# GRU layer pipeline rebalanced: projection evacuation moved to ScalarE, block turnover split in halves, history layout transposed, product slots widened

A Trainium2 kernel in raw Bass, reviewed for correctness before it was run.

## The reference

~~~python
import numpy as np
import jax
import jax.numpy as jnp
def _softmax(x, axis=-1):
    return jax.nn.softmax(x, axis=axis)
def _gelu(x):
    return jax.nn.gelu(x, approximate=True)
def _silu(x):
    return jax.nn.silu(x)
def _sigmoid(x):
    return jax.nn.sigmoid(x)
def _layernorm(x, axis=-1, eps=1e-05):
    m = jnp.mean(x, axis=axis, keepdims=True)
    v = jnp.var(x, axis=axis, keepdims=True)
    return (x - m) / jnp.sqrt(v + eps)
def _scatter_add(tgt, idx, src, axis=0):
    return tgt.at[idx].add(src)
def _segment_sum(src, seg, n):
    return jax.ops.segment_sum(src, seg, n)
kernel_name = 'mk_cond_resid_d2_seqx_r2_6880ef'
def setup_inputs(seed: int=0):
    np.random.seed(seed)
    _w = jnp.asarray
    def _rec_inputs():
        import jax
        import jax.numpy as jnp
        _rk = jax.random.key(seed)
        x = -0.000125 + 0.9999 * jax.random.normal(jax.random.fold_in(_rk, 1), (2, 2048, 512), jnp.float32)
        _lenS = 2048 - jax.random.randint(jax.random.fold_in(_rk, 7), (2,), 0, max(1, 2048 // 4) + 1, jnp.int32)
        _lenS2 = 2048 - jax.random.randint(jax.random.fold_in(_rk, 8), (2,), 0, max(1, 2048 // 4) + 1, jnp.int32)
        cond_1024 = 0.00782532 + 1.00527 * jax.random.normal(jax.random.fold_in(_rk, 11), (2, 512), jnp.float32)
        return (x, cond_1024)
    x, cond_1024 = _rec_inputs()
    def _L0_cond_setup():
        import jax, jax.numpy as jnp
        import numpy as np
        INV_SQRT2 = 0.7071067811865476
        key = jax.random.key(seed)
        k1, k2, k3, k4 = jax.random.split(key, 4)
        B, N, d = (8, 2048, 512)
        scale = 1.0 / np.sqrt(d)
        return {'v': jax.random.normal(k1, (B, N, d), dtype=jnp.float32), 'q_pool': jax.random.normal(k2, (B, d), dtype=jnp.float32), 'W1': jax.random.normal(k3, (d, d), dtype=jnp.float32) * scale, 'b1': jnp.zeros((d,), dtype=jnp.float32), 'W2': jax.random.normal(k4, (d, d), dtype=jnp.float32) * scale, 'b2': jnp.zeros((d,), dtype=jnp.float32)}
    _L0_cond_all = _L0_cond_setup()
    _L0_cond_in = {k: v for k, v in _L0_cond_all.items() if k in ('W1', 'b1', 'W2', 'b2')}
    del _L0_cond_all
    def _L1_cond_setup():
        import jax, jax.numpy as jnp
        import numpy as np
        B, T, D_IN, V_IN, E = (64, 128, 512, 512, 512)
        key = jax.random.key(seed)
        ks = jax.random.split(key, 16)
        s = 0.01
        return {'video': jax.random.normal(ks[0], (B, V_IN), jnp.float32), 'seq': jax.random.normal(ks[1], (B, T, D_IN), jnp.float32), 'W_z': jax.random.normal(ks[2], (D_IN, E), jnp.float32) * s, 'U_z': jax.random.normal(ks[3], (E, E), jnp.float32) * s, 'C_z': jax.random.normal(ks[4], (V_IN, E), jnp.float32) * s, 'b_z': jnp.zeros((E,), jnp.float32), 'W_r': jax.random.normal(ks[5], (D_IN, E), jnp.float32) * s, 'U_r': jax.random.normal(ks[6], (E, E), jnp.float32) * s, 'C_r': jax.random.normal(ks[7], (V_IN, E), jnp.float32) * s, 'b_r': jnp.zeros((E,), jnp.float32), 'W': jax.random.normal(ks[8], (D_IN, E), jnp.float32) * s, 'U': jax.random.normal(ks[9], (E, E), jnp.float32) * s, 'C': jax.random.normal(ks[10], (V_IN, E), jnp.float32) * s, 'b': jnp.zeros((E,), jnp.float32)}
    _L1_cond_all = _L1_cond_setup()
    _L1_cond_in = {k: v for k, v in _L1_cond_all.items() if k in ('W_z', 'U_z', 'C_z', 'b_z', 'W_r', 'U_r', 'C_r', 'b_r', 'W', 'U', 'C', 'b')}
    del _L1_cond_all
    return {'x': x, 'cond_1024': cond_1024, 'L0_cond_W1': _L0_cond_in['W1'], 'L0_cond_b1': _L0_cond_in['b1'], 'L0_cond_W2': _L0_cond_in['W2'], 'L0_cond_b2': _L0_cond_in['b2'], 'L1_cond_W_z': _L1_cond_in['W_z'], 'L1_cond_U_z': _L1_cond_in['U_z'], 'L1_cond_C_z': _L1_cond_in['C_z'], 'L1_cond_b_z': _L1_cond_in['b_z'], 'L1_cond_W_r': _L1_cond_in['W_r'], 'L1_cond_U_r': _L1_cond_in['U_r'], 'L1_cond_C_r': _L1_cond_in['C_r'], 'L1_cond_b_r': _L1_cond_in['b_r'], 'L1_cond_W': _L1_cond_in['W'], 'L1_cond_U': _L1_cond_in['U'], 'L1_cond_C': _L1_cond_in['C'], 'L1_cond_b': _L1_cond_in['b']}
def reference(x, cond_1024, L0_cond_W1, L0_cond_b1, L0_cond_W2, L0_cond_b2, L1_cond_W_z, L1_cond_U_z, L1_cond_C_z, L1_cond_b_z, L1_cond_W_r, L1_cond_U_r, L1_cond_C_r, L1_cond_b_r, L1_cond_W, L1_cond_U, L1_cond_C, L1_cond_b):
    import jax
    import jax.numpy as jnp
    def _L0_cond_ref(v, q_pool, W1, b1, W2, b2):
        import jax, jax.numpy as jnp
        import numpy as np
        INV_SQRT2 = 0.7071067811865476
        B, N, d = v.shape
        h = jax.nn.silu(q_pool @ W1.T + b1)
        gate = jax.nn.sigmoid(h @ W2.T + b2)[:, None, :]
        levels = int(np.log2(N))
        a = v
        details = []
        for _ in range(levels):
            e, o = (a[:, 0::2], a[:, 1::2])
            details.append((e - o) * INV_SQRT2)
            a = (e + o) * INV_SQRT2
        a = a * gate
        for dc in reversed(details):
            dc = dc * gate
            e = (a + dc) * INV_SQRT2
            o = (a - dc) * INV_SQRT2
            n = e.shape[1]
            a = jnp.stack([e, o], axis=2).reshape(B, 2 * n, d)
        return v + a
    def _L1_cond_ref(video, seq, W_z, U_z, C_z, b_z, W_r, U_r, C_r, b_r, W, U, C, b):
        import jax, jax.numpy as jnp
        import numpy as np
        B, T, D_IN, V_IN, E = (64, 128, 512, 512, 512)
        vz = video @ C_z + b_z
        vr = video @ C_r + b_r
        vh = video @ C + b
        xz = jnp.einsum('btd,de->bte', seq, W_z)
        xr = jnp.einsum('btd,de->bte', seq, W_r)
        xh = jnp.einsum('btd,de->bte', seq, W)
        def step(h, xs):
            xzt, xrt, xht = xs
            z = jax.nn.sigmoid(xzt + h @ U_z + vz)
            r = jax.nn.sigmoid(xrt + h @ U_r + vr)
            hh = jnp.tanh(xht + r * h @ U + vh)
            h_new = (1.0 - z) * h + z * hh
            return (h_new, h_new)
        h0 = jnp.zeros((seq.shape[0], U.shape[0]), seq.dtype)
        xs = (jnp.swapaxes(xz, 0, 1), jnp.swapaxes(xr, 0, 1), jnp.swapaxes(xh, 0, 1))
        _, out_t = jax.lax.scan(step, h0, xs)
        return jnp.swapaxes(out_t, 0, 1)
    x = x + _L0_cond_ref(x, cond_1024, L0_cond_W1, L0_cond_b1, L0_cond_W2, L0_cond_b2)
    x = x + _L1_cond_ref(cond_1024, x, L1_cond_W_z, L1_cond_U_z, L1_cond_C_z, L1_cond_b_z, L1_cond_W_r, L1_cond_U_r, L1_cond_C_r, L1_cond_b_r, L1_cond_W, L1_cond_U, L1_cond_C, L1_cond_b)
    return x
_drawn_inputs = setup_inputs
def setup_inputs(seed=0):
    import zlib
    import numpy as np
    out = dict(_drawn_inputs(seed))
    spreads = {'L0_cond_b1': (0.0, 0.8),
     'L0_cond_b2': (0.0, 0.8),
     'L1_cond_b_z': (0.0, 0.8),
     'L1_cond_b_r': (0.0, 2.0),
     'L1_cond_b': (0.0, 0.285)}
    factors = {'L1_cond_U_z': 8.0,
     'L1_cond_C_z': 5.675,
     'L1_cond_W_r': 8.0,
     'L1_cond_U_r': 44.177,
     'L1_cond_C_r': 8.0,
     'L1_cond_U': 5.69}
    for name, (base, spread) in spreads.items():
        noise = np.random.default_rng([zlib.crc32(name.encode()), seed]).standard_normal(out[name].shape)
        drawn = base * np.exp(spread * noise) if base else spread * noise
        out[name] = jnp.asarray(drawn.astype(out[name].dtype))
    for name, factor in factors.items():
        out[name] = (out[name] * factor).astype(out[name].dtype)
    return out
~~~

## The kernel before

This version passed the check below.

~~~python
from contextlib import ExitStack
import concourse.bass as bass
from concourse import mybir
ALU = mybir.AluOpType
ACT = mybir.ActivationFunctionType
F32 = mybir.dt.float32
F16 = mybir.dt.float16
I32 = mybir.dt.int32
AX_X = mybir.AxisListType.X
RMAX = bass.bass_isa.ReduceOp.max
P = 128
R, Z, H = 0, 1, 2
H_SCALE = 2.0 ** 13
EXP_MASK = 0x7F800000
def gru_kernel(nc, x, cond, W1, b1, W2, b2, W_z, U_z, C_z, b_z, W_r, U_r, C_r, b_r, W, U, C, b, out):
    B, T, D = x.shape
    K = D // P
    S = K * B
    HC = K // 2
    HS = S // 2
    TB = P // B
    NB = T // TB
    G = 3
    GM = G * K
    PARTS = 2
    ADDENDS = (2 * PARTS + 1, 2 * PARTS + 1, PARTS + 1)
    WIDE = 32
    SLOT = WIDE + B
    KEEP, NEW = 0, PARTS
    BODY = TB // GM
    TURN = TB - GM * BODY
    assert BODY > K and TURN >= 3
    with ExitStack() as ctx:
        def sb(name, shape, dt=F32):
            return ctx.enter_context(nc.sbuf_tensor(name, shape, dt))
        def psum(name):
            return ctx.enter_context(nc.psum_tensor(name, [P, 512], F32))
        ident = sb("ident", [P, P])
        w_in = sb("w_in", [P, GM, K, P])
        w_stage = sb("w_stage", [P, K, P])
        u_raw = sb("u_raw", [P, G, K, D])
        u_part = sb("u_part", [P, G, PARTS, K, D], F16)
        c_in = sb("c_in", [P, G, K, D])
        mlp_w = sb("mlp_w", [P, 2, K, D])
        mlp_wT = sb("mlp_wT", [P, 2, K, D])
        condT = sb("condT", [P, K, B])
        bias_in = sb("bias_in", [P, 5, K])
        mlp_pre = sb("mlp_pre", [P, 2, S])
        mlp_tanh = sb("mlp_tanh", [P, 2, S])
        mlp_sig = sb("mlp_sig", [P, 2, S])
        hidden = sb("hidden", [P, S])
        gate2 = sb("gate2", [P, S])
        v_raw = sb("v_raw", [P, G, S])
        v_bias = sb("v_bias", [P, GM, B])
        u_max = sb("u_max", [P, G])
        u_all = sb("u_all", [P, G])
        u_lim = sb("u_lim", [P, G])
        u_pow = sb("u_pow", [P, G])
        u_inv = sb("u_inv", [P, G])
        u_scale = sb("u_scale", [P, G])
        pre_scale = sb("pre_scale", [P, G])
        tanh_scale = sb("tanh_scale", [P, G])
        x_tok = sb("x_tok", [P, D])
        y_next = sb("y_next", [P, S, TB])
        y_cur = sb("y_cur", [P, S, TB])
        xp = sb("xp", [P, GM, 2 * TB, B])
        hist = sb("hist", [P, 2 * TB, S])
        oT = sb("oT", [P, S, TB])
        o_tok = sb("o_tok", [P, D])
        h_cur = sb("h_cur", [P, S])
        h_part = sb("h_part", [P, K, 2 * PARTS, B], F16)
        rh = sb("rh", [P, S])
        rh_part = sb("rh_part", [P, K, PARTS, B], F16)
        th_z = sb("th_z", [P, S])
        z_keep = sb("z_keep", [P, S])
        keep = sb("keep", [P, S])
        z_mul = sb("z_mul", [P, S])
        zn = sb("zn", [P, S])
        ps_z, ps_x, ps_o, ps_p = (psum(f"ps_{n}") for n in ("z", "x", "o", "p"))
        pair_r, pair_h = (ctx.enter_context(nc.psum_tensor(f"pair_{n}", [P, 2, 512], F32)) for n in "rh")
        ps_r, ps_h = ([pair[:, hf, :] for hf in range(2)] for pair in (pair_r, pair_h))
        SUM, TANH = 256, 384
        def cols(bank, g, m0, m1):
            slots = bank[:, SLOT * m0:SLOT * m1].rearrange("p (m c) -> p m c", c=SLOT)
            return slots[:, :, SLOT - ADDENDS[g] * B:SLOT].rearrange("p m (a b) -> p m a b", b=B)
        names = ("ld_misc ld_mlp ld_u ld_c ld_w ident_zero ident_ok "
                 "mlp_tr mlp_ev mlp1_mm mlp1_pre mlp1_th mlp1_sig mlp1_h mlp2_mm mlp2_pre mlp2_th mlp2_sig gate_ok "
                 "v_mm v_raw_ok v_ok umax_ok uall_ok upow scale_ok uhi u_ok w_ok "
                 "x_in x_tr y_ok y_copied proj0_mm proj0_ok wst_in proj_mm o_sum o_tr o_ev out_st "
                 "seed0 h0_ready r0_mm r1_mm z_mm z_keep h_ok h0_mm h1_mm r0_sum r1_sum z_sum h0_sum h1_sum r0_th r1_th z_th h0_th h1_th "
                 "rh32_0 rh32_1 rh0 rh1 keep_ok zn0 zn1 hs0 hs1 copied")
        s = {n: ctx.enter_context(nc.semaphore("s_" + n)) for n in names.split()}
        block = ctx.enter_context(nc.Block())
        chunked = lambda w: w.rearrange("(c p) n -> p c n", p=P)
        kb = lambda a: a.rearrange("p (k b) -> p k b", b=B)
        UG, WG, CG = (U_r, U_z, U), (W_r, W_z, W), (C_r, C_z, C)
        half = (slice(0, HS), slice(HS, S))
        BYTES = 16 * B
        @block.sync
        def _(sp):
            xb = [x[bb].rearrange("(n t) d -> n t d", t=TB) for bb in range(B)]
            ob = [out[bb].rearrange("(n t) d -> n t d", t=TB) for bb in range(B)]
            def load_x(n):
                for bb in range(B):
                    sp.dma_start(x_tok[bb * TB:(bb + 1) * TB, :], xb[bb][n]).then_inc(s["x_in"], 16)
            def store_out(n):
                for bb in range(B):
                    sp.dma_start(ob[bb][n], o_tok[bb * TB:(bb + 1) * TB, :]).then_inc(s["out_st"], 16)
            for n, w in enumerate((W1, W2)):
                sp.dma_start(mlp_w[:, n], chunked(w)).then_inc(s["ld_mlp"], 16)
            for k in range(K):
                sp.dma_start(condT[:, k, :], cond[:, k * P:(k + 1) * P].rearrange("b p -> p b"),
                             allow_slow_non_contiguous=True).then_inc(s["ld_misc"], 16)
            for n, v in enumerate((b1, b2, b_r, b_z, b)):
                sp.dma_start(bias_in[:, n, :], v.rearrange("(c p) -> p c", p=P),
                             allow_slow_non_contiguous=True).then_inc(s["ld_misc"], 16)
            load_x(0)
            for n, w in enumerate(UG):
                sp.dma_start(u_raw[:, n], chunked(w)).then_inc(s["ld_u"], 16)
            for n, w in enumerate(WG):
                for m in range(K):
                    sp.dma_start(w_in[:, n * K + m], chunked(w)[:, :, m * P:(m + 1) * P]).then_inc(s["ld_w"], 16)
            for n, w in enumerate(CG):
                sp.dma_start(c_in[:, n], chunked(w)).then_inc(s["ld_c"], 16)
            sp.wait_ge(s["x_tr"], 1)
            load_x(1)
            sp.wait_ge(s["w_ok"], G)
            with sp.Fori(0, NB) as n:
                sp.wait_ge(s["x_tr"], sp.snap(n + 2))
                load_x(sp.snap((n + 2) % NB))
                sp.wait_ge(s["o_ev"], sp.snap(n + 1))
                store_out(sp.snap((n + (NB - 1)) % NB))
                with sp.Fori(0, GM) as i:
                    sp.wait_ge(s["proj_mm"], sp.snap(n * GM + i + 1))
                    sp.dma_start(w_stage[:, :, :], w_in[:, i]).then_inc(s["wst_in"], 16)
            sp.wait_ge(s["o_ev"], NB + 1)
            store_out(NB - 1)
            sp.wait_ge(s["x_in"], BYTES * (NB + 2))
            sp.wait_ge(s["out_st"], BYTES * (NB + 2))
        @block.gpsimd
        def _(pool):
            nc.gpsimd.memset(ident[:, :], 0.0).then_inc(s["ident_zero"], 1)
            pool.wait_ge(s["ident_zero"], 1)
            nc.gpsimd.affine_select(out=ident[:, :], in_=ident[:, :], compare_op=ALU.not_equal, fill=1.0,
                                    base=0, pattern=[[-1, P]], channel_multiplier=1).then_inc(s["ident_ok"], 1)
            nc.gpsimd.memset(h_cur[:, :], 0.0)
            nc.gpsimd.memset(hist[:, TB:2 * TB, :], 0.0)
            nc.gpsimd.memset(y_cur[:, :, :], 0.0)
            nc.gpsimd.memset(h_part[:, 0:HC], 0.0).then_inc(s["hs0"], 1)
            nc.gpsimd.memset(h_part[:, HC:K], 0.0).then_inc(s["hs1"], 1)
            nc.gpsimd.memset(xp[:, :, TB:2 * TB, :], 0.0).then_inc(s["h0_ready"], 1)
            pool.wait_ge(s["umax_ok"], G)
            nc.gpsimd.partition_all_reduce(u_all[:, :], u_max[:, :], P, RMAX).then_inc(s["uall_ok"], 1)
        @block.tensor
        def _(pe):
            pe.wait_ge(s["ident_ok"], 1)
            def transpose_block(bank, src):
                for c in range(K):
                    last = nc.tensor.transpose(bank[:, c * P:(c + 1) * P], src(c), ident[:, :])
                return last
            pe.wait_ge(s["ld_mlp"], 16 * 2)
            for n in range(2):
                for ki in range(K):
                    i = n * K + ki
                    if i >= 2:
                        pe.wait_ge(s["mlp_ev"], i - 1)
                    transpose_block((ps_x, ps_p)[i % 2],
                                    lambda c: mlp_w[:, n, c, ki * P:(ki + 1) * P]).then_inc(s["mlp_tr"], 1)
            pe.wait_ge(s["ld_misc"], 16 * (5 + K))
            pe.wait_ge(s["mlp_ev"], 2 * K)
            def small_product(bank, col, weight, rhs):
                for m in range(K):
                    for k in range(K):
                        last = nc.tensor.matmul(bank[:, col + m * B:col + (m + 1) * B], weight[:, k, m * P:(m + 1) * P],
                                                rhs[:, k, :], start=(k == 0), stop=(k == K - 1))
                return last
            small_product(ps_o, 0, mlp_wT[:, 0], condT).then_inc(s["mlp1_mm"], 1)
            pe.wait_ge(s["mlp1_h"], 1)
            small_product(ps_o, 0, mlp_wT[:, 1], kb(hidden[:, :])).then_inc(s["mlp2_mm"], 1)
            pe.wait_ge(s["x_in"], BYTES)
            transpose_block(ps_x, lambda c: x_tok[:, c * P:(c + 1) * P]).then_inc(s["x_tr"], 1)
            def projection(bank, col, weight, k):
                return nc.tensor.matmul(bank[:, col:col + P], weight[:, k, :],
                                        y_next[:, k * B:(k + 1) * B, :].rearrange("p b t -> p (b t)"),
                                        start=(k == 0), stop=(k == K - 1))
            pe.wait_ge(s["w_ok"], G)
            pe.wait_ge(s["y_ok"], 1)
            pe.wait_ge(s["gate_ok"], 1)
            for g, bank in enumerate((ps_x, ps_o, ps_p)):
                for m in range(K):
                    for k in range(K):
                        last = projection(bank, m * P, w_in[:, g * K + m], k)
                last.then_inc(s["proj0_mm"], 1)
            pe.wait_ge(s["ld_c"], 16 * G)
            for g in range(G):
                last = small_product(ps_z, g * S, c_in[:, g], condT)
            last.then_inc(s["v_mm"], 1)
            pe.wait_ge(s["u_ok"], G)
            pe.wait_ge(s["seed0"], G)
            pe.wait_ge(s["h0_ready"], 1)
            def tile_product(bank, m, g, gm, k, parts, first):
                n = (ADDENDS[g] - 1) * B
                moving = parts[:, k, :, :].rearrange("p a b -> p (a b)").unsqueeze(1).broadcast_to([P, WIDE // n, n])
                for part in range(PARTS):
                    last = nc.tensor.matmul(bank[:, SLOT * m:SLOT * m + WIDE].rearrange("p (r n) -> p r n", n=n),
                                            u_part[:, g, part, k, gm * P:(gm + 1) * P], moving,
                                            start=first and part == 0, stop=False, skip_group_check=True)
                return last
            def staggered(banks, g, parts, src, name, t1):
                def product(mh, m, kh):
                    for k in range(kh * HC, (kh + 1) * HC):
                        last = tile_product(banks[mh], m, g, mh * HC + m, k, parts, k == 0 and m == 0)
                    return last
                pe.wait_ge(s[src + "0"], t1)
                for m in range(HC):
                    product(0, m, 0)
                product(1, 0, 0)
                pe.wait_ge(s[src + "1"], t1)
                for m in range(HC):
                    last = product(0, m, 1)
                last.then_inc(s[name + "0_mm"], 1)
                for m in range(1, HC):
                    product(1, m, 0)
                for m in range(HC):
                    last = product(1, m, 1)
                last.then_inc(s[name + "1_mm"], 1)
            def steps(t0, count, proj=None, turn=None):
                for u in range(count):
                    t1 = pe.snap(t0 + (u + 1))
                    staggered(ps_r, R, h_part, "hs", "r", t1)
                    for m in range(K):
                        for k in range(K):
                            last = tile_product(ps_z, m, Z, m, k, h_part, k == 0 and m == 0)
                    last.then_inc(s["z_mm"], 1)
                    staggered(ps_h, H, rh_part, "rh", "h", t1)
                    if proj is not None:
                        if u == 0:
                            pe.wait_ge(s["wst_in"], proj[0])
                            pe.wait_ge(s["y_ok"], proj[1])
                        if u < K:
                            last = projection(ps_p, 0, w_stage, u)
                        if u == K - 1:
                            last.then_inc(s["proj_mm"], 1)
                    if turn is not None and u == 0:
                        pe.wait_ge(s["x_in"], turn[0])
                        transpose_block(ps_x, lambda c: x_tok[:, c * P:(c + 1) * P]).then_inc(s["x_tr"], 1)
                    if turn is not None and u == 1:
                        put_out(turn[1])
            def put_out(nb):
                pe.wait_ge(s["o_sum"], nb)
                transpose_block(ps_o, lambda c: oT[:, c * B:(c + 1) * B, :].rearrange("p b t -> p (b t)"))\
                    .then_inc(s["o_tr"], 1)
            with nc.Fori(0, NB, engines=[mybir.EngineType.PE], hint_back_edge=True) as n:
                nb = pe.snap(n + 1)
                steps(pe.snap(n * TB), TURN, turn=(pe.snap(n * BYTES + 2 * BYTES), nb))
                y_count = pe.snap(n + 2)
                with pe.Fori(0, GM) as i:
                    steps(pe.snap(n * TB + i * BODY + TURN), BODY, proj=(pe.snap((n * GM + i + 1) * 16), y_count))
            put_out(NB + 1)
        @block.scalar
        def _(act):
            A = nc.scalar.activation
            act.sem_inc(s["out_st"], BYTES)
            for n, nm in enumerate(("mlp1", "mlp2")):
                act.wait_ge(s[nm + "_pre"], 1)
                A(mlp_tanh[:, n, :], mlp_pre[:, n, :], ACT.Tanh, scale=0.5).then_inc(s[nm + "_th"], 1)
            act.wait_ge(s["scale_ok"], 1)
            for g in range(G):
                A(u_part[:, g, 0], u_raw[:, g], ACT.Copy, scale=u_scale[:, g:g + 1]).then_inc(s["uhi"], 1)
            def seed(banks, g, at):
                src = xp[:, g * K:(g + 1) * K, at, :]
                if g == Z:
                    return A(cols(banks, Z, 0, K)[:, :, ADDENDS[Z] - 1, :], src, ACT.Copy)
                to = banks[:, :, 0:SLOT * HC].rearrange("p h (m c) -> p h m c", c=SLOT)
                return A(to[:, :, :, WIDE:SLOT], src.rearrange("p (h m) b -> p h m b", h=2), ACT.Copy)
            act.wait_ge(s["h0_ready"], 1)
            act.wait_ge(s["proj0_ok"], 2 * G)
            for g, banks in ((R, pair_r), (Z, ps_z), (H, pair_h)):
                seed(banks, g, 0).then_inc(s["seed0"], 1)
            scale_reg = [act.alloc_register(f"tanh_scale_{g}") for g in range(G)]
            for g in range(G):
                act.reg_load(scale_reg[g], tanh_scale[0:1, g:g + 1].bitcast(I32))
            def tanh(to, bank, g, n, wait, t1, done):
                act.wait_ge(s[wait], t1)
                A(to, bank[:, SUM:SUM + n], ACT.Tanh, scale=scale_reg[g]).then_inc(s[done], 1)
            def steps(t0, count, ring, turn=None):
                for u in range(count):
                    t1 = act.snap(t0 + (u + 1))
                    prv = act.snap(ring + (u - 1) if u else (ring + (2 * TB - 1)) % (2 * TB))
                    nxt = act.snap(ring + (u + 1) if u < count - 1 else (ring + count) % (2 * TB))
                    for hf in range(2):
                        tanh(ps_r[hf][:, TANH:TANH + HS], ps_r[hf], R, HS, f"r{hf}_sum", t1, f"r{hf}_th")
                    A(hist[:, prv, :], h_cur[:, :], ACT.Copy)
                    tanh(th_z[:, :], ps_z, Z, S, "z_sum", t1, "z_th")
                    seed(pair_r, R, nxt)
                    act.wait_ge(s["z_th"], t1)
                    A(z_keep[:, :], th_z[:, :], ACT.Copy, scale=-0.5, bias=0.5).then_inc(s["z_keep"], 1)
                    A(z_mul[:, :], th_z[:, :], ACT.Copy, scale=H_SCALE / 2, bias=H_SCALE / 2)
                    tanh(ps_h[0][:, TANH:TANH + HS], ps_h[0], H, HS, "h0_sum", t1, "h0_th")
                    seed(ps_z, Z, nxt)
                    tanh(ps_h[1][:, TANH:TANH + HS], ps_h[1], H, HS, "h1_sum", t1, "h1_th")
                    act.wait_ge(s["zn1"], t1)
                    seed(pair_h, H, nxt)
                    if turn is not None and u == 1:
                        act.wait_ge(s["o_sum"], turn)
                        A(y_cur[:, :, :], y_next[:, :, :], ACT.Copy).then_inc(s["y_copied"], 1)
                    if turn is not None and u == 2:
                        put_out(turn)
            def put_out(nb):
                act.wait_ge(s["o_tr"], nb)
                act.wait_ge(s["out_st"], nb * BYTES if isinstance(nb, int) else act.snap(nb * BYTES))
                A(o_tok[:, :], ps_o[:, :], ACT.Copy).then_inc(s["o_ev"], 1)
            with act.Fori(0, NB) as n:
                steps(act.snap(n * TB), TURN, act.snap((n % 2) * TB), act.snap(n + 1))
                with act.Fori(0, GM) as i:
                    steps(act.snap(n * TB + i * BODY + TURN), BODY, act.snap((n % 2) * TB + i * BODY + TURN))
            act.wait_ge(s["h_ok"], T)
            A(hist[:, (T - 1) % (2 * TB), :], h_cur[:, :], ACT.Copy).then_inc(s["copied"], 1)
            put_out(NB + 1)
        @block.vector
        def _(dve):
            V = nc.vector
            for i in range(2 * K):
                dve.wait_ge(s["mlp_tr"], i + 1)
                V.tensor_copy(mlp_wT[:, i // K, i % K, :], (ps_x, ps_p)[i % 2][:, :]).then_inc(s["mlp_ev"], 1)
            dve.wait_ge(s["ld_misc"], 16 * (5 + K))
            def bcast(v):
                return v.unsqueeze(2).broadcast_to([P, K, B])
            def mlp_layer(n):
                nm = ("mlp1", "mlp2")[n]
                dve.wait_ge(s[nm + "_mm"], 1)
                V.tensor_tensor(kb(mlp_pre[:, n, :]), kb(ps_o[:, 0:S]), bcast(bias_in[:, n, :]),
                                ALU.add).then_inc(s[nm + "_pre"], 1)
                dve.wait_ge(s[nm + "_th"], 1)
                V.tensor_scalar(mlp_sig[:, n, :], mlp_tanh[:, n, :], 0.5, 0.5, ALU.mult, ALU.add).then_inc(s[nm + "_sig"], 1)
                dve.wait_ge(s[nm + "_sig"], 1)
                if n == 0:
                    dve.wait_ge(s["mlp1_pre"], 1)
                    V.tensor_tensor(hidden[:, :], mlp_pre[:, 0, :], mlp_sig[:, 0, :], ALU.mult).then_inc(s["mlp1_h"], 1)
                else:
                    V.tensor_scalar(gate2[:, :], mlp_sig[:, 1, :], 2.0, None, ALU.add).then_inc(s["gate_ok"], 1)
            dve.wait_ge(s["ld_u"], 16 * G)
            for g in range(G):
                V.tensor_reduce(u_max[:, g:g + 1], u_raw[:, g].rearrange("p k n -> p (k n)"), AX_X, ALU.max,
                                apply_absolute_value=True).then_inc(s["umax_ok"], 1)
            mlp_layer(0)
            dve.wait_ge(s["uall_ok"], 1)
            V.tensor_scalar(u_lim[:, :], u_all[:, :], 1e-20, 1e20, ALU.max, ALU.min).then_inc(s["upow"], 1)
            dve.wait_ge(s["upow"], 1)
            V.tensor_scalar(u_pow[:, :].bitcast(I32), u_lim[:, :].bitcast(I32), EXP_MASK, None,
                            ALU.bitwise_and).then_inc(s["upow"], 1)
            dve.wait_ge(s["upow"], 2)
            V.tensor_scalar(u_inv[:, :].bitcast(I32), u_pow[:, :].bitcast(I32), EXP_MASK, None,
                            ALU.bitwise_xor).then_inc(s["upow"], 1)
            for g in range(G):
                V.tensor_scalar(tanh_scale[:, g:g + 1], u_pow[:, g:g + 1], 2.0 ** -28, None, ALU.mult)
            dve.wait_ge(s["upow"], 3)
            for g in range(G):
                V.tensor_scalar(pre_scale[:, g:g + 1], u_inv[:, g:g + 1], 2.0 ** (27 if g == H else 26), None, ALU.mult)
            V.tensor_scalar(u_scale[:, :], u_inv[:, :], 2.0 ** 13, None, ALU.mult).then_inc(s["scale_ok"], 1)
            dve.wait_ge(s["ld_w"], 16 * GM)
            dve.wait_ge(s["scale_ok"], 1)
            for g in range(G):
                wg = w_in[:, g * K:(g + 1) * K].rearrange("p m k n -> p (m k n)")
                V.tensor_scalar(wg, wg, pre_scale[:, g:g + 1], None, ALU.mult).then_inc(s["w_ok"], 1)
            mlp_layer(1)
            dve.wait_ge(s["gate_ok"], 1)
            def make_y(nb):
                dve.wait_ge(s["x_tr"], nb)
                V.tensor_tensor(y_next[:, :, :], ps_x[:, :].rearrange("p (c t) -> p c t", t=TB),
                                gate2[:, :].unsqueeze(2).broadcast_to([P, S, TB]), ALU.mult).then_inc(s["y_ok"], 1)
            make_y(1)
            for g in range(G):
                dve.wait_ge(s["uhi"], g + 1)
                flat = lambda a: a.rearrange("p k n -> p (k n)")
                V.scalar_tensor_tensor(flat(u_part[:, g, 1]), flat(u_raw[:, g]), u_scale[:, g:g + 1],
                                       flat(u_part[:, g, 0]), ALU.mult, ALU.subtract).then_inc(s["u_ok"], 1)
            dve.wait_ge(s["v_mm"], 1)
            for g in range(G):
                last = V.tensor_tensor(kb(v_raw[:, g, :]), kb(ps_z[:, g * S:(g + 1) * S]), bcast(bias_in[:, 2 + g, :]), ALU.add)
            last.then_inc(s["v_raw_ok"], 1)
            dve.wait_ge(s["v_raw_ok"], 1)
            for g in range(G):
                last = V.tensor_scalar(v_bias[:, g * K:(g + 1) * K, :], kb(v_raw[:, g, :]), pre_scale[:, g:g + 1], None, ALU.mult)
            last.then_inc(s["v_ok"], 1)
            dve.wait_ge(s["v_ok"], 1)
            for g, bank in enumerate((ps_x, ps_o, ps_p)):
                dve.wait_ge(s["proj0_mm"], g + 1)
                src = bank[:, :].rearrange("p (m b t) -> p m t b", b=B, t=TB)
                for bb in range(B):
                    V.tensor_tensor(xp[:, g * K:(g + 1) * K, 0:TB, bb], src[:, :, :, bb],
                                    v_bias[:, g * K:(g + 1) * K, bb:bb + 1].broadcast_to([P, K, TB]),
                                    ALU.add).then_inc(s["proj0_ok"], 1)
            dve.wait_ge(s["h0_ready"], 1)
            dve.sem_inc(s["proj_mm"], 1)
            def total(bank, g, m, done):
                return V.tensor_reduce(bank[:, SUM:SUM + m * B].rearrange("p (m b) -> p m b", b=B),
                                       cols(bank, g, 0, m).rearrange("p m a b -> p m b a"), AX_X, ALU.add).then_inc(s[done], 1)
            def step(t1):
                kc = (slice(0, HC), slice(HC, K))
                def gated_high(hf):
                    dve.wait_ge(s[f"r{hf}_th"], t1)
                    V.scalar_tensor_tensor(rh_part[:, kc[hf], 0, :], kb(ps_r[hf][:, TANH:TANH + HS]), 1.0,
                                           kb(h_cur[:, half[hf]]), ALU.add, ALU.mult)
                def gated_full(hf):
                    V.scalar_tensor_tensor(rh[:, half[hf]], ps_r[hf][:, TANH:TANH + HS], 1.0, h_cur[:, half[hf]],
                                           ALU.add, ALU.mult).then_inc(s[f"rh32_{hf}"], 1)
                def gated_low(hf):
                    dve.wait_ge(s[f"rh32_{hf}"], t1)
                    V.tensor_tensor(rh_part[:, kc[hf], 1, :], kb(rh[:, half[hf]]), rh_part[:, kc[hf], 0, :],
                                    ALU.subtract).then_inc(s[f"rh{hf}"], 1)
                for hf in range(2):
                    dve.wait_ge(s[f"r{hf}_mm"], t1)
                    total(ps_r[hf], R, HC, f"r{hf}_sum")
                for hf in range(2):
                    gated_high(hf)
                    gated_full(hf)
                    gated_low(hf)
                dve.wait_ge(s["z_mm"], t1)
                total(ps_z, Z, K, "z_sum")
                dve.wait_ge(s["h0_mm"], t1)
                total(ps_h[0], H, HC, "h0_sum")
                dve.wait_ge(s["z_keep"], t1)
                V.tensor_tensor(h_part[:, :, KEEP, :], kb(z_keep[:, :]), kb(h_cur[:, :]), ALU.mult)
                V.tensor_tensor(keep[:, :], z_keep[:, :], h_cur[:, :], ALU.mult).then_inc(s["keep_ok"], 1)
                def keep_low():
                    dve.wait_ge(s["keep_ok"], t1)
                    V.tensor_tensor(h_part[:, :, KEEP + 1, :], kb(keep[:, :]), h_part[:, :, KEEP, :], ALU.subtract)
                def new_high(hf):
                    dve.wait_ge(s[f"h{hf}_th"], t1)
                    V.tensor_tensor(h_part[:, kc[hf], NEW, :], kb(z_mul[:, half[hf]]),
                                    kb(ps_h[hf][:, TANH:TANH + HS]), ALU.mult)
                def new_full(hf):
                    V.tensor_tensor(zn[:, half[hf]], z_mul[:, half[hf]], ps_h[hf][:, TANH:TANH + HS],
                                    ALU.mult).then_inc(s[f"zn{hf}"], 1)
                def new_low(hf):
                    dve.wait_ge(s[f"zn{hf}"], t1)
                    V.tensor_tensor(h_part[:, kc[hf], NEW + 1, :], kb(zn[:, half[hf]]), h_part[:, kc[hf], NEW, :],
                                    ALU.subtract).then_inc(s[f"hs{hf}"], 1)
                dve.wait_ge(s["h1_mm"], t1)
                total(ps_h[1], H, HC, "h1_sum")
                new_high(0)
                new_full(0)
                keep_low()
                new_low(0)
                new_high(1)
                new_full(1)
                new_low(1)
                V.tensor_tensor(h_cur[:, :], keep[:, :], zn[:, :], ALU.add).then_inc(s["h_ok"], 1)
            def store_projection(count, i, ring):
                dve.wait_ge(s["proj_mm"], count)
                V.tensor_tensor(xp[:, i, bass.ds(ring, TB), :].rearrange("p t b -> p b t"),
                                ps_p[:, 0:P].rearrange("p (b t) -> p b t", t=TB),
                                v_bias[:, i, :].unsqueeze(2).broadcast_to([P, B, TB]), ALU.add)
            def make_out(ring):
                V.scalar_tensor_tensor(oT[:, :, :], hist[:, bass.ds(ring, TB), :].rearrange("p t c -> p c t"), 1.0 / H_SCALE,
                                       y_cur[:, :, :], ALU.mult, ALU.add).then_inc(s["o_sum"], 1)
            def steps(t0, count, proj=None, turn=None):
                for u in range(count):
                    step(dve.snap(t0 + (u + 1)))
                    if proj is not None and u == K - 1:
                        store_projection(*proj)
                    if turn is not None and u == 0:
                        make_out(turn[0])
                    if turn is not None and u == 2:
                        dve.wait_ge(s["y_copied"], turn[1])
                        make_y(turn[2])
            with dve.Fori(0, NB) as n:
                other = dve.snap(((n + 1) % 2) * TB)
                steps(dve.snap(n * TB), TURN, turn=(other, dve.snap(n + 1), dve.snap(n + 2)))
                with dve.Fori(0, GM) as i:
                    steps(dve.snap(n * TB + i * BODY + TURN), BODY, proj=(dve.snap(n * GM + i + 2), i, other))
            dve.wait_ge(s["copied"], 1)
            make_out((NB - 1) % 2 * TB)
_INS = ["x", "cond_1024", "L0_cond_W1", "L0_cond_b1", "L0_cond_W2", "L0_cond_b2",
        "L1_cond_W_z", "L1_cond_U_z", "L1_cond_C_z", "L1_cond_b_z",
        "L1_cond_W_r", "L1_cond_U_r", "L1_cond_C_r", "L1_cond_b_r",
        "L1_cond_W", "L1_cond_U", "L1_cond_C", "L1_cond_b"]
def kernel(**inputs):
    import numpy as _np
    import concourse.bacc as _bacc
    from concourse import mybir as _mybir
    from concourse.bass_utils import run_bass_kernel_spmd as _run
    nc = _bacc.Bacc("TRN2", target_bir_lowering=False, num_devices=1)
    arrays, args = {}, []
    for name in _INS:
        a = _np.ascontiguousarray(inputs[name])
        arrays[f"in_{name}"] = a
        args.append(nc.dram_tensor(f"in_{name}", a.shape, _mybir.dt.from_np(a.dtype), kind="ExternalInput").ap())
    shape = inputs["x"].shape
    args.append(nc.dram_tensor("out_dram", shape, _mybir.dt.float32, kind="ExternalOutput").ap())
    gru_kernel(nc, *args)
    r = _run(nc, [arrays], core_ids=[0])
    return r.results[0]["out_dram"]
~~~

## The change

The change takes work off VectorE, which sits on the recurrent critical path. ScalarE now adds the bias and evacuates each next-block projection. The output sum, the copy of `y` and the making of the next `y` are split into halves spread over the four turn steps. `hist` is stored channel-major so that the output sum reads contiguous runs. Product slots grow to 48 columns, the last matmul of each bank writes only the replica that is read, and output stores move behind the weight staging loop.

~~~diff
--- before.py
+++ after.py
@@ -23,9 +23,9 @@
     G = 3
     GM = G * K
     PARTS = 2
     ADDENDS = (2 * PARTS + 1, 2 * PARTS + 1, PARTS + 1)
-    WIDE = 32
+    WIDE = 48
     SLOT = WIDE + B
     KEEP, NEW = 0, PARTS
     BODY = TB // GM
     TURN = TB - GM * BODY
@@ -63,9 +63,9 @@
         x_tok = sb("x_tok", [P, D])
         y_next = sb("y_next", [P, S, TB])
         y_cur = sb("y_cur", [P, S, TB])
         xp = sb("xp", [P, GM, 2 * TB, B])
-        hist = sb("hist", [P, 2 * TB, S])
+        hist = sb("hist", [P, S, 2 * TB])
         oT = sb("oT", [P, S, TB])
         o_tok = sb("o_tok", [P, D])
         h_cur = sb("h_cur", [P, S])
         h_part = sb("h_part", [P, K, 2 * PARTS, B], F16)
@@ -85,9 +85,9 @@
             return slots[:, :, SLOT - ADDENDS[g] * B:SLOT].rearrange("p m (a b) -> p m a b", b=B)
         names = ("ld_misc ld_mlp ld_u ld_c ld_w ident_zero ident_ok "
                  "mlp_tr mlp_ev mlp1_mm mlp1_pre mlp1_th mlp1_sig mlp1_h mlp2_mm mlp2_pre mlp2_th mlp2_sig gate_ok "
                  "v_mm v_raw_ok v_ok umax_ok uall_ok upow scale_ok uhi u_ok w_ok "
-                 "x_in x_tr y_ok y_copied proj0_mm proj0_ok wst_in proj_mm o_sum o_tr o_ev out_st "
+                 "x_in x_tr y_ok y_copied proj0_mm proj0_ok wst_in proj_mm xp_ok o_sum o_tr o_ev out_st "
                  "seed0 h0_ready r0_mm r1_mm z_mm z_keep h_ok h0_mm h1_mm r0_sum r1_sum z_sum h0_sum h1_sum r0_th r1_th z_th h0_th h1_th "
                  "rh32_0 rh32_1 rh0 rh1 keep_ok zn0 zn1 hs0 hs1 copied")
         s = {n: ctx.enter_context(nc.semaphore("s_" + n)) for n in names.split()}
         block = ctx.enter_context(nc.Block())
@@ -127,13 +127,13 @@
             sp.wait_ge(s["w_ok"], G)
             with sp.Fori(0, NB) as n:
                 sp.wait_ge(s["x_tr"], sp.snap(n + 2))
                 load_x(sp.snap((n + 2) % NB))
-                sp.wait_ge(s["o_ev"], sp.snap(n + 1))
-                store_out(sp.snap((n + (NB - 1)) % NB))
                 with sp.Fori(0, GM) as i:
                     sp.wait_ge(s["proj_mm"], sp.snap(n * GM + i + 1))
                     sp.dma_start(w_stage[:, :, :], w_in[:, i]).then_inc(s["wst_in"], 16)
+                sp.wait_ge(s["o_ev"], sp.snap(n + 1))
+                store_out(sp.snap((n + (NB - 1)) % NB))
             sp.wait_ge(s["o_ev"], NB + 1)
             store_out(NB - 1)
             sp.wait_ge(s["x_in"], BYTES * (NB + 2))
             sp.wait_ge(s["out_st"], BYTES * (NB + 2))
@@ -143,9 +143,9 @@
             pool.wait_ge(s["ident_zero"], 1)
             nc.gpsimd.affine_select(out=ident[:, :], in_=ident[:, :], compare_op=ALU.not_equal, fill=1.0,
                                     base=0, pattern=[[-1, P]], channel_multiplier=1).then_inc(s["ident_ok"], 1)
             nc.gpsimd.memset(h_cur[:, :], 0.0)
-            nc.gpsimd.memset(hist[:, TB:2 * TB, :], 0.0)
+            nc.gpsimd.memset(hist[:, :, TB:2 * TB], 0.0)
             nc.gpsimd.memset(y_cur[:, :, :], 0.0)
             nc.gpsimd.memset(h_part[:, 0:HC], 0.0).then_inc(s["hs0"], 1)
             nc.gpsimd.memset(h_part[:, HC:K], 0.0).then_inc(s["hs1"], 1)
             nc.gpsimd.memset(xp[:, :, TB:2 * TB, :], 0.0).then_inc(s["h0_ready"], 1)
@@ -183,9 +183,9 @@
                 return nc.tensor.matmul(bank[:, col:col + P], weight[:, k, :],
                                         y_next[:, k * B:(k + 1) * B, :].rearrange("p b t -> p (b t)"),
                                         start=(k == 0), stop=(k == K - 1))
             pe.wait_ge(s["w_ok"], G)
-            pe.wait_ge(s["y_ok"], 1)
+            pe.wait_ge(s["y_ok"], 2)
             pe.wait_ge(s["gate_ok"], 1)
             for g, bank in enumerate((ps_x, ps_o, ps_p)):
                 for m in range(K):
                     for k in range(K):
@@ -197,20 +197,25 @@
             last.then_inc(s["v_mm"], 1)
             pe.wait_ge(s["u_ok"], G)
             pe.wait_ge(s["seed0"], G)
             pe.wait_ge(s["h0_ready"], 1)
-            def tile_product(bank, m, g, gm, k, parts, first):
+            def tile_product(bank, m, g, gm, k, parts, first, closing=False):
                 n = (ADDENDS[g] - 1) * B
-                moving = parts[:, k, :, :].rearrange("p a b -> p (a b)").unsqueeze(1).broadcast_to([P, WIDE // n, n])
+                own = parts[:, k, :, :].rearrange("p a b -> p (a b)")
+                slot = bank[:, SLOT * m:SLOT * m + WIDE]
                 for part in range(PARTS):
-                    last = nc.tensor.matmul(bank[:, SLOT * m:SLOT * m + WIDE].rearrange("p (r n) -> p r n", n=n),
-                                            u_part[:, g, part, k, gm * P:(gm + 1) * P], moving,
+                    weight = u_part[:, g, part, k, gm * P:(gm + 1) * P]
+                    if closing and part == PARTS - 1:
+                        return nc.tensor.matmul(slot[:, WIDE - n:WIDE], weight, own, start=False, stop=False, skip_group_check=True)
+                    last = nc.tensor.matmul(slot.rearrange("p (r n) -> p r n", n=n), weight,
+                                            own.unsqueeze(1).broadcast_to([P, WIDE // n, n]),
                                             start=first and part == 0, stop=False, skip_group_check=True)
                 return last
             def staggered(banks, g, parts, src, name, t1):
                 def product(mh, m, kh):
                     for k in range(kh * HC, (kh + 1) * HC):
-                        last = tile_product(banks[mh], m, g, mh * HC + m, k, parts, k == 0 and m == 0)
+                        last = tile_product(banks[mh], m, g, mh * HC + m, k, parts, k == 0 and m == 0,
+                                            m == HC - 1 and k == K - 1)
                     return last
                 pe.wait_ge(s[src + "0"], t1)
                 for m in range(HC):
                     product(0, m, 0)
@@ -229,9 +234,9 @@
                     t1 = pe.snap(t0 + (u + 1))
                     staggered(ps_r, R, h_part, "hs", "r", t1)
                     for m in range(K):
                         for k in range(K):
-                            last = tile_product(ps_z, m, Z, m, k, h_part, k == 0 and m == 0)
+                            last = tile_product(ps_z, m, Z, m, k, h_part, k == 0 and m == 0, m == K - 1 and k == K - 1)
                     last.then_inc(s["z_mm"], 1)
                     staggered(ps_h, H, rh_part, "rh", "h", t1)
                     if proj is not None:
                         if u == 0:
@@ -243,18 +248,18 @@
                             last.then_inc(s["proj_mm"], 1)
                     if turn is not None and u == 0:
                         pe.wait_ge(s["x_in"], turn[0])
                         transpose_block(ps_x, lambda c: x_tok[:, c * P:(c + 1) * P]).then_inc(s["x_tr"], 1)
-                    if turn is not None and u == 1:
+                    if turn is not None and u == 2:
                         put_out(turn[1])
             def put_out(nb):
-                pe.wait_ge(s["o_sum"], nb)
+                pe.wait_ge(s["o_sum"], nb * 2 if isinstance(nb, int) else pe.snap(nb * 2))
                 transpose_block(ps_o, lambda c: oT[:, c * B:(c + 1) * B, :].rearrange("p b t -> p (b t)"))\
                     .then_inc(s["o_tr"], 1)
             with nc.Fori(0, NB, engines=[mybir.EngineType.PE], hint_back_edge=True) as n:
                 nb = pe.snap(n + 1)
                 steps(pe.snap(n * TB), TURN, turn=(pe.snap(n * BYTES + 2 * BYTES), nb))
-                y_count = pe.snap(n + 2)
+                y_count = pe.snap(n * 2 + 4)
                 with pe.Fori(0, GM) as i:
                     steps(pe.snap(n * TB + i * BODY + TURN), BODY, proj=(pe.snap((n * GM + i + 1) * 16), y_count))
             put_out(NB + 1)
         @block.scalar
@@ -282,16 +287,24 @@
                 act.reg_load(scale_reg[g], tanh_scale[0:1, g:g + 1].bitcast(I32))
             def tanh(to, bank, g, n, wait, t1, done):
                 act.wait_ge(s[wait], t1)
                 A(to, bank[:, SUM:SUM + n], ACT.Tanh, scale=scale_reg[g]).then_inc(s[done], 1)
-            def steps(t0, count, ring, turn=None):
+            def store_projection(i, ring, bb):
+                return A(xp[:, i, bass.ds(ring, TB), bb], ps_p[:, bb * TB:(bb + 1) * TB], ACT.Identity,
+                         bias=v_bias[:, i, bb:bb + 1])
+            def steps(t0, count, ring, turn=None, proj=None):
                 for u in range(count):
                     t1 = act.snap(t0 + (u + 1))
+                    if proj is not None and u == K:
+                        act.wait_ge(s["proj_mm"], act.snap(proj[2] + 2))
+                        store_projection(proj[0], proj[1], 0)
                     prv = act.snap(ring + (u - 1) if u else (ring + (2 * TB - 1)) % (2 * TB))
                     nxt = act.snap(ring + (u + 1) if u < count - 1 else (ring + count) % (2 * TB))
                     for hf in range(2):
                         tanh(ps_r[hf][:, TANH:TANH + HS], ps_r[hf], R, HS, f"r{hf}_sum", t1, f"r{hf}_th")
-                    A(hist[:, prv, :], h_cur[:, :], ACT.Copy)
+                    A(hist[:, :, bass.ds(prv, 1)], h_cur[:, :].unsqueeze(2), ACT.Copy)
+                    if proj is not None and u == K:
+                        store_projection(proj[0], proj[1], 1).then_inc(s["xp_ok"], 1)
                     tanh(th_z[:, :], ps_z, Z, S, "z_sum", t1, "z_th")
                     seed(pair_r, R, nxt)
                     act.wait_ge(s["z_th"], t1)
                     A(z_keep[:, :], th_z[:, :], ACT.Copy, scale=-0.5, bias=0.5).then_inc(s["z_keep"], 1)
@@ -299,24 +312,28 @@
                     tanh(ps_h[0][:, TANH:TANH + HS], ps_h[0], H, HS, "h0_sum", t1, "h0_th")
                     seed(ps_z, Z, nxt)
                     tanh(ps_h[1][:, TANH:TANH + HS], ps_h[1], H, HS, "h1_sum", t1, "h1_th")
                     act.wait_ge(s["zn1"], t1)
+                    if proj is not None and u == K:
+                        act.wait_ge(s["xp_ok"], act.snap(proj[2] + 1))
                     seed(pair_h, H, nxt)
-                    if turn is not None and u == 1:
-                        act.wait_ge(s["o_sum"], turn)
-                        A(y_cur[:, :, :], y_next[:, :, :], ACT.Copy).then_inc(s["y_copied"], 1)
-                    if turn is not None and u == 2:
+                    if turn is not None and u in (1, 2):
+                        act.wait_ge(s["o_sum"], act.snap(turn * 2 + (u - 2)))
+                        A(y_cur[:, half[u - 1], :], y_next[:, half[u - 1], :], ACT.Copy).then_inc(s["y_copied"], 1)
+                    if turn is not None and u == 3:
                         put_out(turn)
             def put_out(nb):
                 act.wait_ge(s["o_tr"], nb)
                 act.wait_ge(s["out_st"], nb * BYTES if isinstance(nb, int) else act.snap(nb * BYTES))
                 A(o_tok[:, :], ps_o[:, :], ACT.Copy).then_inc(s["o_ev"], 1)
             with act.Fori(0, NB) as n:
+                other = act.snap(((n + 1) % 2) * TB)
                 steps(act.snap(n * TB), TURN, act.snap((n % 2) * TB), act.snap(n + 1))
                 with act.Fori(0, GM) as i:
-                    steps(act.snap(n * TB + i * BODY + TURN), BODY, act.snap((n % 2) * TB + i * BODY + TURN))
+                    steps(act.snap(n * TB + i * BODY + TURN), BODY, act.snap((n % 2) * TB + i * BODY + TURN),
+                          proj=(i, other, act.snap(n * GM + i)))
             act.wait_ge(s["h_ok"], T)
-            A(hist[:, (T - 1) % (2 * TB), :], h_cur[:, :], ACT.Copy).then_inc(s["copied"], 1)
+            A(hist[:, :, (T - 1) % (2 * TB)], h_cur[:, :], ACT.Copy).then_inc(s["copied"], 1)
             put_out(NB + 1)
         @block.vector
         def _(dve):
             V = nc.vector
@@ -364,13 +381,16 @@
                 wg = w_in[:, g * K:(g + 1) * K].rearrange("p m k n -> p (m k n)")
                 V.tensor_scalar(wg, wg, pre_scale[:, g:g + 1], None, ALU.mult).then_inc(s["w_ok"], 1)
             mlp_layer(1)
             dve.wait_ge(s["gate_ok"], 1)
-            def make_y(nb):
+            def make_y(part, nb, n=None):
                 dve.wait_ge(s["x_tr"], nb)
-                V.tensor_tensor(y_next[:, :, :], ps_x[:, :].rearrange("p (c t) -> p c t", t=TB),
-                                gate2[:, :].unsqueeze(2).broadcast_to([P, S, TB]), ALU.mult).then_inc(s["y_ok"], 1)
-            make_y(1)
+                if n is not None:
+                    dve.wait_ge(s["y_copied"], dve.snap(n * 2 + (part + 1)))
+                V.tensor_tensor(y_next[:, half[part], :], ps_x[:, :].rearrange("p (c t) -> p c t", t=TB)[:, half[part], :],
+                                gate2[:, half[part]].unsqueeze(2).broadcast_to([P, HS, TB]), ALU.mult).then_inc(s["y_ok"], 1)
+            for part in range(2):
+                make_y(part, 1)
             for g in range(G):
                 dve.wait_ge(s["uhi"], g + 1)
                 flat = lambda a: a.rearrange("p k n -> p (k n)")
                 V.scalar_tensor_tensor(flat(u_part[:, g, 1]), flat(u_raw[:, g]), u_scale[:, g:g + 1],
@@ -446,33 +466,26 @@
                 new_high(1)
                 new_full(1)
                 new_low(1)
                 V.tensor_tensor(h_cur[:, :], keep[:, :], zn[:, :], ALU.add).then_inc(s["h_ok"], 1)
-            def store_projection(count, i, ring):
-                dve.wait_ge(s["proj_mm"], count)
-                V.tensor_tensor(xp[:, i, bass.ds(ring, TB), :].rearrange("p t b -> p b t"),
-                                ps_p[:, 0:P].rearrange("p (b t) -> p b t", t=TB),
-                                v_bias[:, i, :].unsqueeze(2).broadcast_to([P, B, TB]), ALU.add)
-            def make_out(ring):
-                V.scalar_tensor_tensor(oT[:, :, :], hist[:, bass.ds(ring, TB), :].rearrange("p t c -> p c t"), 1.0 / H_SCALE,
-                                       y_cur[:, :, :], ALU.mult, ALU.add).then_inc(s["o_sum"], 1)
-            def steps(t0, count, proj=None, turn=None):
+            def make_out(part, ring):
+                V.scalar_tensor_tensor(oT[:, half[part], :], hist[:, half[part], bass.ds(ring, TB)], 1.0 / H_SCALE,
+                                       y_cur[:, half[part], :], ALU.mult, ALU.add).then_inc(s["o_sum"], 1)
+            def steps(t0, count, turn=None):
                 for u in range(count):
                     step(dve.snap(t0 + (u + 1)))
-                    if proj is not None and u == K - 1:
-                        store_projection(*proj)
-                    if turn is not None and u == 0:
-                        make_out(turn[0])
-                    if turn is not None and u == 2:
-                        dve.wait_ge(s["y_copied"], turn[1])
-                        make_y(turn[2])
+                    if turn is not None and u < 2:
+                        make_out(u, turn[0])
+                    if turn is not None and u >= 2:
+                        make_y(u - 2, turn[2], turn[1])
             with dve.Fori(0, NB) as n:
                 other = dve.snap(((n + 1) % 2) * TB)
-                steps(dve.snap(n * TB), TURN, turn=(other, dve.snap(n + 1), dve.snap(n + 2)))
+                steps(dve.snap(n * TB), TURN, turn=(other, n, dve.snap(n + 2)))
                 with dve.Fori(0, GM) as i:
-                    steps(dve.snap(n * TB + i * BODY + TURN), BODY, proj=(dve.snap(n * GM + i + 2), i, other))
+                    steps(dve.snap(n * TB + i * BODY + TURN), BODY)
             dve.wait_ge(s["copied"], 1)
-            make_out((NB - 1) % 2 * TB)
+            for part in range(2):
+                make_out(part, (NB - 1) % 2 * TB)
 _INS = ["x", "cond_1024", "L0_cond_W1", "L0_cond_b1", "L0_cond_W2", "L0_cond_b2",
         "L1_cond_W_z", "L1_cond_U_z", "L1_cond_C_z", "L1_cond_b_z",
         "L1_cond_W_r", "L1_cond_U_r", "L1_cond_C_r", "L1_cond_b_r",
         "L1_cond_W", "L1_cond_U", "L1_cond_C", "L1_cond_b"]
~~~

## The check

The check is the build for the chip, then a run in the instruction-level simulator with its race detector on. The run must end, and the outputs must be finite and agree with the reference within bounds. The ways it can end:

A. it passes
B. a data race: two accesses to the same memory (SBUF, PSUM or DRAM) that nothing orders, a PSUM bank conflict among them
C. a semaphore race: a wait that different increments can meet, or an increment or clear that is not ordered with a wait and can change what the wait sees
D. deadlock or hang: instructions wait on each other for ever, whether the build finds the cycle, the simulator stops, or the run times out
E. NaN or inf turns up in an output or on the way
F. wrong values: finite, but they differ from the reference by more than the check allows
G. a read of memory that was never written or still holds another tile's data, or an access out of bounds
H. the build refuses the kernel: no space, an operand or instruction that the hardware rules do not allow, or a check of the builder such as low-precision accumulation
I. the chip stops the program with an error

## The review, before the run

Constants: K=4, S=8, TB=64, NB=32, GM=12, BODY=5, TURN=4. So `u == K` is the last step of a body, and turn steps are u=0..3. Both `make_y` halves (u=2,3) and `put_out` (u=3) exist.

**xp, now written and read by ScalarE.** `store_projection` writes row i of the other ring half at u=4. Seeds read the current half except at i=11, u=4, where `nxt` wraps to the other half.
- There R reads rows 0-3 and Z reads rows 4-7. Both were covered by `xp_ok` waits in earlier bodies.
- H reads rows 8-11, including the row just written. It comes after `act.wait_ge(s["xp_ok"], act.snap(proj[2] + 1))`, value n*12+i+1, which matches one increment per body. Safe.

**ps_p.** PE finishes at u=3 and increments `proj_mm`. With VectorE's initial 1 the count is n*12+i+2, exactly what ScalarE waits for. The initial increment precedes PE's first one through SP's wait and `wst_in`, so the count is unambiguous. PE next writes `ps_p` at u=0 of the next body, after `hs1`. That follows `h1_th`, which follows both ScalarE reads in program order. There is no bank overlap, because PE skips `ps_p` at u=4.

**y_next / y_cur / oT.**
- `o_sum` rises by two per turn. ScalarE waits 2n+1 and 2n+2, and PE waits 2n+2. The final wait is 66 = 2*32+2.
- `y_copied` waits are 2n+1 and 2n+2.
- `y_ok` is 2 after setup and 2n+4 after turn n, matching `y_count`.
- PE's last reads of `y_next` in a block precede the `r0_mm` that VectorE waits on, so the removed `proj_mm` wait on VectorE loses no ordering.
- PE overwrites `ps_x` in setup only after `y_ok` reaches 2, when both halves have been read.

**hist.** The last column of the old block is written at turn u=0, before `z_keep`. VectorE waits on `z_keep` before `make_out(0)`. Later ScalarE writes go to the other half. The strided columns interleave with the reads but share no bytes. The old xp had the same interleaving between VectorE writes and ScalarE reads, and it passed. Columns 64..127 are cleared; 0..63 are all written before iteration 1 reads them.

**SP order and deadlock.** The store of iteration n follows the twelve stagings. The last staging needs `proj_mm` n*12+12, which body 10 supplies. ScalarE needs that store only at turn n+1, u=3. PE at u=2 needs `o_sum` from VectorE's u=1, and VectorE at u=3 needs `y_copied` from ScalarE's u=2. There is no cycle. `out_st` ends at 34*32, as SP expects. The early store to block 31 precedes the final one through `out_st` and `o_ev`.

**PSUM slots.** SLOT=50, so four slots end at 200, below SUM=256. 48 divides by 8 and by 4. `cols` reads 40:50 for R and Z, and 44:50 for H: the last replica plus the seed. The closing matmul adds its last part to exactly `slot[:, WIDE - n:WIDE]`. The replicas it skips are never read. The columns already have their written bits set, so `start=False` accumulates, as the Trainium skill's "PSUM — Partial Sum Buffer" page describes.

**Numerics and shapes.** Identity with a per-partition bias gives the same fp32 sum as the old add. `ps_p` columns are (b t), so `bb * TB` slices are right. The `hist` slices match `oT` and `y_cur` at [128, 4, 64]. `v_bias` is complete before `proj0_ok`, which ScalarE waits for.

**Least trusted place.** `bias=v_bias[:, i, bb:bb+1]` is a pointer operand whose offset depends on the loop register. Earlier code used such offsets only for tensor operands, so an operand rule could refuse it. `turn * 2 + (u - 2)` also adds -1 inside a register expression, though its value stays at least 1. Neither shows a concrete violation.

Chances: A 79%, B 6%, C 1%, D 2%, E 1%, F 3%, G 1%, H 6%, I 1%.

Forecast: A

## The result

The version passed the check. It also gave the right result on a Trainium2 chip.

## Which parts matter

Each of these was run through the same check:

- the change without its part at lines 131 to 147 (from `sp.wait_ge(s["o_ev"], sp.snap(n + 1))`) of the kernel before: was refused by the build ("IndexError: slice (Some(64), Some(128), None) for dimension 1 is out of range [0, 8] for [128, 8, 128] /   line 505, in kernel: gru_kernel(nc, *args) /   line 140, in gru_kernel: @block.gpsimd")
- the change without its part at lines 286 to 307 (from `def steps(t0, count, ring, turn=None):`) of the kernel before: was refused by the build ("IndexError: For AP AP { tensor: Py(0x7fc41e812840), offset: Int(0), ap: BoxedI64Pairs([[1024, 128], [128, 8], [1, 128]]), const_val: None, runtime_checks: RuntimeChecks(None), dep_tracking_offset: None }, index RuntimeValue(val=BinaryOp(left=RuntimeValue(val=BinaryOp(left=RuntimeValue(val=BinaryOp(left=RuntimeValue(val=BinaryOp(left=RuntimeValue(val=RegisterHandles(handles=(RegisterHandle(name="Activation_Activation___fori_1351_i_snap_1354", engine=Activation),)), min_val=0, max_val=31, guaranteed_mod_val=0, out_of_modulus=1), right=RuntimeValue(val=2, m")
- the change without its part at lines 314 to 474 (from `steps(act.snap(n * TB), TURN, act.snap((n % 2) * TB), act.snap(n + 1))`) of the kernel before: was refused by the build ("IndexError: index 127 for dimension 1 is out of range [0, 8) for [128, 8, 128]. Note bass does not support negative indexing. /   line 507, in kernel: gru_kernel(nc, *args) /   line 265, in gru_kernel: @block.scalar")

## Why

The version passed and also gave the right result on a Trainium2 chip. The orderings below are read from the code.

**`xp`: ScalarE both writes and reads it.** Here GM=12, K=4, BODY=5 and TB=64.
- `store_projection` runs at `u == K`, the last step of a body, and writes row i of the other ring half. The seeds of that step read that half only at i=11, where `nxt` wraps.
- The R and Z seeds then read rows 0-3 and 4-7, written in earlier bodies whose `xp_ok` waits have passed.
- The H seed reads rows 8-11, including the row just written. It follows `act.wait_ge(s["xp_ok"], act.snap(proj[2] + 1))`, that is n*12+i+1, matching one increment per body.
- Without that wait, the order between writing row 11 and reading it would rest on the same step's waits for `z_th` and `zn1`, whose increments come from or follow ScalarE instructions issued after the write (not run).

**`ps_p`.**
- PE finishes a projection at u=3. With VectorE's initial `dve.sem_inc(s["proj_mm"], 1)`, the count is then n*12+i+2, the value ScalarE awaits.
- PE does not touch `ps_p` at u=4.
- Its next write, in the next body, follows `hs1`. That follows `h1_th`, which ScalarE raises after both reads. That write also comes after PE's wait for `rh1` of its own step, which needs that step's `r1_th` from ScalarE, so `hs1` is not the only ordering.

**Halved turnover: the counts of `o_sum`, `y_copied` and `y_ok` double.**
- `o_sum` rises by two per turn. ScalarE waits for 2n+1 and 2n+2. PE waits for 2n+2 and finally 66 = 2*32+2.
- `y_copied` is awaited at 2n+1 and 2n+2.
- `y_ok` is 2 after setup and 2n+4 after turn n, matching `y_count = pe.snap(n * 2 + 4)`. With the old n+2, the first trip's value of 2 would already be met by setup, so that wait would order nothing there. The order would then rest on PE's wait for `rh1` earlier in the same step, which VectorE raises after both halves in its program order (not run).
- `pe.wait_ge(s["y_ok"], 2)` in setup also protects `ps_x`. At 1, the projection could overwrite that bank, and read `y_next`, while the second half was still being made (not run).

**`oT` and `ps_o`.** VectorE rewrites `oT` at the next block's turn, 62 steps after PE's transposes at u=2, so the step handshakes lie between. ScalarE empties `ps_o` at u=3, before PE writes it again.

**`hist`.** The old block's last column is written at turn step 0, ahead of `z_keep`, for which VectorE waits before `make_out`. Later columns go to the other half. Strided columns interleave with the reads but share no byte, and the race detector accepted this.

**Product slots.** SLOT is 50, so four slots end at 200, below SUM=256. 48 divides by 8 and by 4. The sum reads 40:50 of each slot for R and Z, and 44:50 for H. The closing matmul adds its last part into `slot[:, WIDE - n:WIDE]`, exactly the replica that is read. Closing on another replica would drop part of a product from the sum (not run).

**SP order.** The last staging of a block needs n*12+12 of `proj_mm`, which body 10 supplies. ScalarE needs that block's store only at step 3 of the next turn. No cycle follows.

**What the runs with a part left out show.** All three were refused by the build, and all three errors are `IndexError`s on a [128, 8, 128] tensor, the new shape of `hist`. The first and third name dimension 1; the second is cut off before it names one. They show that the memset, the per-step copy and the final copy must change together with the allocation. They test none of the semaphores, the slot width, the closing matmul or the store order. Nothing shown gives timings, so whether the change is faster is not settled.

## On a chip

The check's race detector reports PSUM bank conflicts, but a simulator pass is not itself evidence of how the chip treats same-bank accesses and hidden accumulate bits, which the Trainium skill's "PSUM — Partial Sum Buffer" page says can end in an error or in silently wrong sums. Here a chip run is reported and its result was right. How many runs were made, and with which inputs, is not shown.

## The review in hindsight

The forecast was right. The deciding step was turning each new count into numbers: `y_ok` 2n+4, `o_sum` up to 66, `y_copied` 2n+1 and 2n+2, `xp_ok` n*12+i+1. It also singled out i=11, u=4, where `nxt` wraps and the H seed reads the row just written. That is the one trip of each block where the H seed reads a row written in the same step.

The place it trusted least was `bias=v_bias[:, i, bb:bb+1]`, a pointer operand with a register offset. The build and both runs accepted it. The review said that no violation was visible there and held H to 6%.

There is one real gap. It names `oT` in a heading but gives only the counts that let PE read it. It does not say what keeps VectorE from rewriting `oT` in the next turn, nor what keeps PE from rewriting `ps_o` while ScalarE empties it, though `put_out` moved by one step. Both are safe because most of a block's step handshakes lie between. For `hist`, it supported the interleaved columns by analogy with the old `xp`. The analogy held, and the run with the race detector is what settles it.

## What to carry to other kernels

When one operation is split in halves, recompute every wait on its semaphore, setup and final waits included, because an old threshold can be met by setup alone. When work moves to another engine, check the producer's wait, the next writer of the source buffer, and the trip where the ring index wraps. When a buffer's layout changes, follow every access to it: here each of the three runs left such an access unchanged and was refused by the build.
